# Moving the per-batch run count and part of the attention key/value preparation from VectorE to ScalarE in the edge-sorting phase

A Trainium2 kernel in raw Bass, reviewed for correctness before it was run.

## The reference

~~~python
import numpy as np
import jax
import jax.numpy as jnp
def _softmax(x, axis=-1):
    return jax.nn.softmax(x, axis=axis)
def _gelu(x):
    return jax.nn.gelu(x, approximate=True)
def _silu(x):
    return jax.nn.silu(x)
def _sigmoid(x):
    return jax.nn.sigmoid(x)
def _layernorm(x, axis=-1, eps=1e-05):
    m = jnp.mean(x, axis=axis, keepdims=True)
    v = jnp.var(x, axis=axis, keepdims=True)
    return (x - m) / jnp.sqrt(v + eps)
def _scatter_add(tgt, idx, src, axis=0):
    return tgt.at[idx].add(src)
def _segment_sum(src, seg, n):
    return jax.ops.segment_sum(src, seg, n)
kernel_name = 'mk_gps_d1_gnn_r8_f39080'
def setup_inputs(seed: int=0):
    np.random.seed(seed)
    _w = jnp.asarray
    def _rec_inputs():
        import jax
        import jax.numpy as jnp
        _gk = jax.random.key(seed)
        x = -0.0003713 + 1 * jax.random.normal(jax.random.fold_in(_gk, 1), (6250, 256), jnp.float32)
        src = jax.random.randint(jax.random.fold_in(_gk, 2), (200000,), 0, 6250, jnp.int32)
        dst = jnp.minimum((6250 * jax.random.uniform(jax.random.fold_in(_gk, 3), (200000,)) ** 2.0).astype(jnp.int32), 49999)
        _o = jnp.argsort(dst, stable=True)
        src = src[_o]
        dst = dst[_o]
        edge_weight = jax.random.uniform(jax.random.fold_in(_gk, 12), (200000,), jnp.float32, 0.0, 0.999999)
        return (x, src, dst, edge_weight)
    x, src, dst, edge_weight = _rec_inputs()
    def _L0_gnn_setup():
        import jax, jax.numpy as jnp
        import numpy as np
        N_NODES = 6250
        N_EDGES = 100000
        D = 256
        key = jax.random.key(seed)
        k1, k2, k3, k4, k5, k6 = jax.random.split(key, 6)
        x = jax.random.normal(k1, (N_NODES, D), dtype=jnp.float32)
        edge_row = jax.random.randint(k2, (N_EDGES,), 0, N_NODES, dtype=jnp.int32)
        edge_col = jax.random.randint(k3, (N_EDGES,), 0, N_NODES, dtype=jnp.int32)
        edge_val = jax.random.uniform(k4, (N_EDGES,), dtype=jnp.float32)
        stdv = 1.0 / np.sqrt(D)
        weight = jax.random.uniform(k5, (D, D), minval=-stdv, maxval=stdv, dtype=jnp.float32)
        bias = jax.random.uniform(k6, (D,), minval=-stdv, maxval=stdv, dtype=jnp.float32)
        return {'x': x, 'edge_row': edge_row, 'edge_col': edge_col, 'edge_val': edge_val, 'weight': weight, 'bias': bias}
    _L0_gnn_all = _L0_gnn_setup()
    _L0_gnn_in = {k: v for k, v in _L0_gnn_all.items() if k in ('weight', 'bias')}
    del _L0_gnn_all
    def _L0_mix_setup():
        import jax, jax.numpy as jnp
        import numpy as np
        D_MODEL = 256
        NHEAD = 8
        D_HEAD = D_MODEL // NHEAD
        DIM_FF = 1024
        B, L = (4, 2048)
        LN_EPS = 1e-05
        def _layernorm(x, g, b):
            mu = jnp.mean(x, axis=-1, keepdims=True)
            var = jnp.mean((x - mu) ** 2, axis=-1, keepdims=True)
            return (x - mu) * jax.lax.rsqrt(var + LN_EPS) * g + b
        def _phi(x):
            return jnp.where(x > 0, x + 1.0, jnp.exp(x))
        key = jax.random.key(seed)
        ks = jax.random.split(key, 16)
        s_in = 1.0 / np.sqrt(D_MODEL)
        s_ff = 1.0 / np.sqrt(DIM_FF)
        inp = {'x': jax.random.normal(ks[0], (B, L, D_MODEL), dtype=jnp.float32), 'Wq': jax.random.normal(ks[1], (D_MODEL, D_MODEL), dtype=jnp.float32) * s_in, 'bq': jnp.zeros((D_MODEL,), jnp.float32), 'Wk': jax.random.normal(ks[2], (D_MODEL, D_MODEL), dtype=jnp.float32) * s_in, 'bk': jnp.zeros((D_MODEL,), jnp.float32), 'Wv': jax.random.normal(ks[3], (D_MODEL, D_MODEL), dtype=jnp.float32) * s_in, 'bv': jnp.zeros((D_MODEL,), jnp.float32), 'Wo': jax.random.normal(ks[4], (D_MODEL, D_MODEL), dtype=jnp.float32) * s_in, 'bo': jnp.zeros((D_MODEL,), jnp.float32), 'W1': jax.random.normal(ks[5], (D_MODEL, DIM_FF), dtype=jnp.float32) * s_in, 'b1': jnp.zeros((DIM_FF,), jnp.float32), 'W2': jax.random.normal(ks[6], (DIM_FF, D_MODEL), dtype=jnp.float32) * s_ff, 'b2': jnp.zeros((D_MODEL,), jnp.float32), 'ln1_g': jnp.ones((D_MODEL,), jnp.float32), 'ln1_b': jnp.zeros((D_MODEL,), jnp.float32), 'ln2_g': jnp.ones((D_MODEL,), jnp.float32), 'ln2_b': jnp.zeros((D_MODEL,), jnp.float32)}
        return inp
    _L0_mix_all = _L0_mix_setup()
    _L0_mix_in = {k: v for k, v in _L0_mix_all.items() if k in ('Wq', 'bq', 'Wk', 'bk', 'Wv', 'bv', 'Wo', 'bo', 'W1', 'b1', 'W2', 'b2', 'ln1_g', 'ln1_b', 'ln2_g', 'ln2_b')}
    del _L0_mix_all
    def _L0_ffn_setup():
        import jax, jax.numpy as jnp
        import numpy as np
        E = 8
        K = 2
        D = 256
        H = 512
        DOUT = 256
        EPS = 1e-05
        key = jax.random.key(seed)
        ks = jax.random.split(key, 9)
        s = 0.02
        return {'x': jax.random.normal(ks[0], (4, 1024, D), jnp.float32), 'gamma': 1.0 + 0.05 * jax.random.normal(ks[1], (D,), jnp.float32), 'beta': 0.05 * jax.random.normal(ks[2], (D,), jnp.float32), 'Wr': 0.01 * jax.random.normal(ks[3], (D, E), jnp.float32), 'br': jnp.zeros((E,), jnp.float32), 'W1': s * jax.random.normal(ks[4], (E, D, H), jnp.float32), 'b1': s * jax.random.normal(ks[5], (E, H), jnp.float32), 'W2': s * jax.random.normal(ks[6], (E, H, DOUT), jnp.float32), 'b2': s * jax.random.normal(ks[7], (E, DOUT), jnp.float32)}
    _L0_ffn_all = _L0_ffn_setup()
    _L0_ffn_in = {k: v for k, v in _L0_ffn_all.items() if k in ('gamma', 'beta', 'Wr', 'br', 'W1', 'b1', 'W2', 'b2')}
    del _L0_ffn_all
    return {'x': x, 'src': src, 'dst': dst, 'edge_weight': edge_weight, 'L0_gnn_weight': _L0_gnn_in['weight'], 'L0_gnn_bias': _L0_gnn_in['bias'], 'L0_mix_Wq': _L0_mix_in['Wq'], 'L0_mix_bq': _L0_mix_in['bq'], 'L0_mix_Wk': _L0_mix_in['Wk'], 'L0_mix_bk': _L0_mix_in['bk'], 'L0_mix_Wv': _L0_mix_in['Wv'], 'L0_mix_bv': _L0_mix_in['bv'], 'L0_mix_Wo': _L0_mix_in['Wo'], 'L0_mix_bo': _L0_mix_in['bo'], 'L0_mix_W1': _L0_mix_in['W1'], 'L0_mix_b1': _L0_mix_in['b1'], 'L0_mix_W2': _L0_mix_in['W2'], 'L0_mix_b2': _L0_mix_in['b2'], 'L0_mix_ln1_g': _L0_mix_in['ln1_g'], 'L0_mix_ln1_b': _L0_mix_in['ln1_b'], 'L0_mix_ln2_g': _L0_mix_in['ln2_g'], 'L0_mix_ln2_b': _L0_mix_in['ln2_b'], 'L0_ffn_gamma': _L0_ffn_in['gamma'], 'L0_ffn_beta': _L0_ffn_in['beta'], 'L0_ffn_Wr': _L0_ffn_in['Wr'], 'L0_ffn_br': _L0_ffn_in['br'], 'L0_ffn_W1': _L0_ffn_in['W1'], 'L0_ffn_b1': _L0_ffn_in['b1'], 'L0_ffn_W2': _L0_ffn_in['W2'], 'L0_ffn_b2': _L0_ffn_in['b2']}
def reference(x, src, dst, edge_weight, L0_gnn_weight, L0_gnn_bias, L0_mix_Wq, L0_mix_bq, L0_mix_Wk, L0_mix_bk, L0_mix_Wv, L0_mix_bv, L0_mix_Wo, L0_mix_bo, L0_mix_W1, L0_mix_b1, L0_mix_W2, L0_mix_b2, L0_mix_ln1_g, L0_mix_ln1_b, L0_mix_ln2_g, L0_mix_ln2_b, L0_ffn_gamma, L0_ffn_beta, L0_ffn_Wr, L0_ffn_br, L0_ffn_W1, L0_ffn_b1, L0_ffn_W2, L0_ffn_b2):
    import jax
    import jax.numpy as jnp
    def _L0_gnn_ref(x, edge_row, edge_col, edge_val, weight, bias):
        import jax, jax.numpy as jnp
        import numpy as np
        N_NODES = 6250
        N_EDGES = 100000
        D = 256
        support = x @ weight
        msgs = edge_val[:, None] * support[edge_col]
        agg = jax.ops.segment_sum(msgs, edge_row, num_segments=N_NODES)
        return jax.nn.relu(agg + bias + x)
    def _L0_mix_ref(x, Wq, bq, Wk, bk, Wv, bv, Wo, bo, W1, b1, W2, b2, ln1_g, ln1_b, ln2_g, ln2_b):
        import jax, jax.numpy as jnp
        import numpy as np
        D_MODEL = 256
        NHEAD = 8
        D_HEAD = D_MODEL // NHEAD
        DIM_FF = 1024
        B, L = (4, 2048)
        LN_EPS = 1e-05
        def _layernorm(x, g, b):
            mu = jnp.mean(x, axis=-1, keepdims=True)
            var = jnp.mean((x - mu) ** 2, axis=-1, keepdims=True)
            return (x - mu) * jax.lax.rsqrt(var + LN_EPS) * g + b
        def _phi(x):
            return jnp.where(x > 0, x + 1.0, jnp.exp(x))
        Bq, Lq, _ = x.shape
        q = (x @ Wq + bq).reshape(Bq, Lq, NHEAD, D_HEAD)
        k = (x @ Wk + bk).reshape(Bq, Lq, NHEAD, D_HEAD)
        v = (x @ Wv + bv).reshape(Bq, Lq, NHEAD, D_HEAD)
        q_phi = _phi(q)
        k_phi = _phi(k)
        kv = jnp.einsum('blhd,blhe->bhde', k_phi, v)
        k_sum = k_phi.sum(axis=1)
        z = 1.0 / (jnp.einsum('blhd,bhd->blh', q_phi, k_sum) + 1e-06)
        out = jnp.einsum('blhd,bhde,blh->blhe', q_phi, kv, z)
        out = out.reshape(Bq, Lq, D_MODEL) @ Wo + bo
        x = _layernorm(x + out, ln1_g, ln1_b)
        ff = jax.nn.relu(x @ W1 + b1) @ W2 + b2
        x = _layernorm(x + ff, ln2_g, ln2_b)
        return x
    def _L0_ffn_ref(x, gamma, beta, Wr, br, W1, b1, W2, b2):
        import jax, jax.numpy as jnp
        import numpy as np
        E = 8
        K = 2
        D = 256
        H = 512
        DOUT = 256
        EPS = 1e-05
        mu = jnp.mean(x, axis=-1, keepdims=True)
        var = jnp.mean(jnp.square(x - mu), axis=-1, keepdims=True)
        xn = (x - mu) * jax.lax.rsqrt(var + EPS) * gamma + beta
        logits = jnp.einsum('bsd,de->bse', xn, Wr) + br
        top_vals, top_idx = jax.lax.top_k(logits, K)
        w = jax.nn.softmax(top_vals, axis=-1)
        w_full = jnp.einsum('bsk,bske->bse', w, jax.nn.one_hot(top_idx, E, dtype=w.dtype))
        y = jnp.zeros(x.shape[:-1] + (DOUT,), x.dtype)
        for e in range(E):
            h = jax.nn.gelu(jnp.einsum('bsd,dh->bsh', xn, W1[e]) + b1[e], approximate=False)
            y_e = jnp.einsum('bsh,hd->bsd', h, W2[e]) + b2[e]
            y = y + y_e * w_full[..., e, None]
        return y
    xn = _layernorm(x, axis=-1)
    x = x + _L0_gnn_ref(xn, src, dst, edge_weight, L0_gnn_weight, L0_gnn_bias) + _L0_mix_ref(xn[None], L0_mix_Wq, L0_mix_bq, L0_mix_Wk, L0_mix_bk, L0_mix_Wv, L0_mix_bv, L0_mix_Wo, L0_mix_bo, L0_mix_W1, L0_mix_b1, L0_mix_W2, L0_mix_b2, L0_mix_ln1_g, L0_mix_ln1_b, L0_mix_ln2_g, L0_mix_ln2_b)[0]
    x = x + _L0_ffn_ref(_layernorm(x, axis=-1)[None], L0_ffn_gamma, L0_ffn_beta, L0_ffn_Wr, L0_ffn_br, L0_ffn_W1, L0_ffn_b1, L0_ffn_W2, L0_ffn_b2)[0]
    return x
_drawn_inputs = setup_inputs
def setup_inputs(seed=0):
    import zlib
    import numpy as np
    out = dict(_drawn_inputs(seed))
    spreads = {'L0_mix_bq': (0.0, 2.0),
     'L0_mix_bk': (0.0, 2.0),
     'L0_mix_bv': (0.0, 0.1),
     'L0_mix_bo': (0.0, 0.1),
     'L0_mix_b1': (0.0, 0.376),
     'L0_mix_b2': (0.0, 0.274),
     'L0_mix_ln1_g': (1.0, 0.2),
     'L0_mix_ln1_b': (0.0, 0.1),
     'L0_mix_ln2_g': (1.0, 0.2),
     'L0_mix_ln2_b': (0.0, 0.1),
     'L0_ffn_br': (0.0, 0.409)}
    factors = {'L0_gnn_bias': 6.044,
     'L0_mix_Wq': 8.0,
     'L0_mix_Wk': 8.0,
     'L0_mix_Wv': 8.0,
     'L0_ffn_gamma': 8.0,
     'L0_ffn_beta': 8.0,
     'L0_ffn_Wr': 4.198,
     'L0_ffn_W1': 2.955,
     'L0_ffn_b1': 22.764,
     'L0_ffn_W2': 2.87,
     'L0_ffn_b2': 21.729}
    for name, (base, spread) in spreads.items():
        noise = np.random.default_rng([zlib.crc32(name.encode()), seed]).standard_normal(out[name].shape)
        drawn = base * np.exp(spread * noise) if base else spread * noise
        out[name] = jnp.asarray(drawn.astype(out[name].dtype))
    for name, factor in factors.items():
        out[name] = (out[name] * factor).astype(out[name].dtype)
    return out
~~~

## The kernel before

This version passed the check below.

Parts that the change does not touch are left out, as marked.

~~~python
import concourse.bass as bass
from concourse import mybir
from contextlib import ExitStack
F32 = mybir.dt.float32
BF16 = mybir.dt.bfloat16
F16 = mybir.dt.float16
F32R = mybir.dt.float32r
I32 = mybir.dt.int32
U32 = mybir.dt.uint32
ALU = mybir.AluOpType
ACT = mybir.ActivationFunctionType
AX = mybir.AxisListType.X
ds = bass.ds
P = 128
N = 6250
NE = 200000
D = 256
KC = D // P
NH = 8
DH = D // NH
FF = 1024
FC = FF // P
E = 8
H = 512
HC = H // P
EPS = 1e-5
NB = -(-N // P)
LASTN = N - (NB - 1) * P
GB = 4
FULL = NB // GB
assert NB == FULL * GB + 1
EDGE_COLS = NE // P
TAILE = NE - P * EDGE_COLS
JT = 7
CH = 8
STREAMS = 2
BATCH = JT * CH
NQ = -(-(EDGE_COLS + 1) // BATCH)
ECP = NQ * BATCH
PAIRS = NQ // 2
assert NQ == 2 * PAIRS and PAIRS == FULL + 2
NOWHERE = 60 * P
RUN = 16
KP = 104
NF = 6
RECW = 8
assert (JT * P + NB * (RUN - 1)) // RUN <= KP
DUP = JT
MROWS = NB + DUP
assert MROWS == 56
ROOM = STREAMS * (RUN - 1)
GT = 2
GS = GT * P
HALF_G = 4
HT = HALF_G * GT
NG = (NE + NB * (ROOM + GS - 1)) // GS
WIN = 8
SLOTS = -(-NG // (2 * HALF_G)) * 2
NG = SLOTS * HALF_G
BODY = 2 * WIN
BODIES = SLOTS // BODY
REST = SLOTS - BODIES * BODY
assert BODIES == FULL + 1 and REST == 2
WT = WIN * HT
NWIN = 2 * BODIES + 1
NSLOT = NG * GS
CARRY = 2 * HALF_G
assert NG // 2 <= 512
ZERO_DMAS = 16
assert NSLOT * RECW % (P * ZERO_DMAS) == 0
ZW0 = NSLOT * RECW // (P * ZERO_DMAS)
DUMP = 2048
assert KP * RUN <= DUMP
TOPK = 2
CAP = NB * P + P
NTILE = (TOPK * NB * P + E * (P - 1)) // P
ZW = D + E + 4
TOK = D + E
RING = 4
TILE_STEPS = (NTILE - 2) // RING - 1
SLACK = 2
# ... lines 82 to 100 left out
def over_turns(eng, chain, first, last, per, body):
    if chain is not None:
        chain.turn(0, 0)
    with eng.Fori(first, last) as i:
        if chain is not None:
            chain.off, chain.k = i * per - first * per, 0
        body(i)
        if chain is not None:
            chain.end_turn(per)
    if chain is not None:
        chain.after(last - first, per)
def over_sort(eng, chain, per, body):
    body(0, GB, GB, False)
    over_turns(eng, chain, 1, FULL - 1, per, lambda i: body(i, GB, GB, True))
    body(FULL - 1, GB, 1, True)
    body(FULL, 1, 0, True)
    body(FULL + 1, 0, 0, False)
def over_bodies(eng, chain, per, body):
    body(0, 0, GB, GB, BODY)
    over_turns(eng, chain, 1, FULL - 1, per, lambda n: body(n, GB, GB, GB, BODY))
    body(FULL - 1, GB, GB, 1, BODY)
    body(FULL, GB, 1, 0, BODY)
    body(FULL + 1, 1, 0, 0, REST)
KEPT_CREDIT = 1
SORT_SEQ = 42
BODY_SEQ = 16
def program(nc, x, src, dst, edge_weight, gnn_w, gnn_b, Wq, bq, Wk, bk, Wv, bv, Wo, bo,
            W1, b1, W2, b2, ln1_g, ln1_b, ln2_g, ln2_b, gamma, beta, Wr, br, eW1, eb1, eW2, eb2, out):
    support = nc.dram_tensor("support", (NB * P, D), F32).ap()
    slots = nc.dram_tensor("slots", (NSLOT + STREAMS * DUMP, RECW), BF16).ap()
    xnb = nc.dram_tensor("xnb", (NB * P, D), F32).ap()
    resid = nc.dram_tensor("resid", (NB * P, D), F32).ap()
    agg = nc.dram_tensor("agg", (NB * P, D), F32).ap()
    routed = nc.dram_tensor("routed", (E * CAP + P, ZW), F32).ap()
    total = nc.dram_tensor("total", (CAP, D), F32).ap()
    ctx = ExitStack()
    with ctx:
        def sem(name):
            return ctx.enter_context(nc.semaphore(name))
        def alloc(stack, name, shape, dt=F32):
            return stack.enter_context(nc.sbuf_tensor(name, shape, dt))
# ... lines 142 to 145 left out
        ps = [ctx.enter_context(nc.psum_tensor(f"ps{i}", [P, 512], F32)) for i in range(8)]
# ... lines 147 to 189 left out
        piece = alloc(sorting, "piece", [P, JT, KP, CH], BF16)
        spread = alloc(sorting, "spread", [P, JT, RUN, NF, CH], BF16)
        onehot = [alloc(sorting, f"onehot{k}", [P, JT, NB, CH], BF16) for k in range(2)]
        place = alloc(sorting, "place", [P, JT, RUN, CH], BF16)
        same = alloc(sorting, "same", [P, JT, JT, CH], BF16)
        rec = [alloc(sorting, f"rec{k}", [P, CH, RUN, RECW], BF16) for k in range(2)]
        st_pos = [alloc(sorting, f"st_pos{k}", [P, CH], I32) for k in range(2)]
        tot = alloc(sorting, "tot", [P, STREAMS, NB])
# ... lines 198 to 200 left out
        runs = alloc(sorting, "runs", [P, CH + STREAMS, NB + 1])
        nrun = alloc(sorting, "nrun", [P, CH, NB + 1], I32)
        first = alloc(sorting, "first", [P, CH, NB + 1])
        shift = alloc(sorting, "shift", [P, CH, NB + 1])
        reach = alloc(sorting, "reach", [P, CH, NB + 1])
        top_shift = alloc(sorting, "top_shift", [P, CH])
        rank = alloc(sorting, "rank", [P, NB, CH], F16)
        pos_i = alloc(sorting, "pos_i", [P, BATCH], I32)
        low_i = alloc(sorting, "low_i", [P, BATCH], I32)
        low_b = alloc(sorting, "low_b", [P, BATCH], BF16)
        high_b = alloc(sorting, "high_b", [P, BATCH], BF16)
        xin = alloc(sorting, "xin", [P, GB, D])
        xn1 = alloc(sorting, "xn1", [P, GB, D])
        xnT1 = alloc(sorting, "xnT1", [P, KC, GB * P])
        kraw = alloc(sorting, "kraw", [P, 2, D])
        kneg = alloc(sorting, "kneg", [P, 2, D])
        kphi = alloc(sorting, "kphi", [P, 2, D])
        vaug = alloc(sorting, "vaug", [P, 2, KC, P + 4])
        sup_sb = alloc(sorting, "sup_sb", [P, GB, D])
        sorting.close()
        keep = alloc(early, "keep", [P, NG])
        dest_i = alloc(early, "dest_i", [P, NG], I32)
        raws = [alloc(early, f"raws{a}", [P, WIN * HALF_G, GT, RECW], BF16) for a in range(2)]
        t_dst = [alloc(early, f"t_dst{a}", [P, WT], I32) for a in range(2)]
        t_low = [alloc(early, f"t_low{a}", [P, WT]) for a in range(2)]
        t_w = [alloc(early, f"t_w{a}", [P, WT]) for a in range(2)]
        rows = [alloc(early, f"rows{h}", [P, HT, D]) for h in range(2)]
        hot = [alloc(early, f"hot{h}", [P, HT, P]) for h in range(2)]
        carry = alloc(early, "carry", [P, CARRY, D])
# ... lines 230 to 247 left out
        R = alloc(early, "R", [P, NB + 1, D])
# ... lines 249 to 320 left out
        oh_done = sem("oh_done")
        oh_read = sem("oh_read")
        tot_done = sem("tot_done")
        gspan_done = sem("gspan_done")
        gcol_done = sem("gcol_done")
        idx_done = sem("idx_done")
        t1v_done = sem("t1v_done")
        op_done = sem("op_done")
        sorted_ = sem("sorted")
        rec_done = sem("rec_done")
        var_done = sem("var_done")
        std_done = sem("std_done")
        xn_done = sem("xn_done")
        tr_done = sem("tr_done")
        trc_done = sem("trc_done")
        kv_done = sem("kv_done")
        kv_read = sem("kv_read")
        kneg_done = sem("kneg_done")
        kexp_done = sem("kexp_done")
        kphi_done = sem("kphi_done")
        acc_done = sem("acc_done")
        sup_done = sem("sup_done")
        sup_read = sem("sup_read")
        sup_stored = sem("sup_stored")
        kvacc_done = sem("kvacc_done")
        kvbd_done = sem("kvbd_done")
        iota_done = sem("iota_done")
        flags_done = sem("flags_done")
        flags_summed = sem("flags_summed")
        dest_done = sem("dest_done")
# ... lines 351 to 425 left out
        MIXW_DMAS = 18
        LATE_DMAS = 4
        SCAT_ALL = NQ * CH // STREAMS * 16
        STORES = 16 * (FULL + 1)
        block = ctx.enter_context(nc.Block())
        @block.sync
        def _(sp):
# ... lines 433 to 447 left out
            for n, a in enumerate((bo, b2, ln1_g, ln1_b, ln2_g, ln2_b, gnn_b)):
                sp.dma_start(row_b[:, n, :], a.partition_broadcast(P)).then_inc(mixw_in, 16)
            sp.dma_start(bkv_b[:, 0:D], bk.partition_broadcast(P)).then_inc(mixw_in, 16)
            sp.dma_start(bkv_b[:, D:2 * D], bv.partition_broadcast(P)).then_inc(mixw_in, 16)
            with nc.allow_non_contiguous_dma(reason="bias columns, a few kilobytes"):
                sp.dma_start(bq_col[:, :], bq.rearrange("(c p) -> p c", p=P)).then_inc(mixw_in, 16)
# ... lines 454 to 472 left out
            sp.dma_start(xnb[0:GB * P, :].rearrange("(t p) d -> p t d", p=P), xb2[:, :, :]).then_inc(xnb_stored, 16)
            def body(n, prev, cur, nxt, count):
                if nxt:
                    sp.wait_ge(xn2_done, n + 1)
# ... lines 477 to 504 left out
            FIRST = 2 * GB
# ... lines 506 to 564 left out
        def _(pool):
# ... lines 566 to 616 left out
            pool.iota(iota_g, [[1, NG]], base=0, channel_multiplier=0, allow_small_or_imprecise_dtypes=True).then_inc(iota_done, 1)
            def body(n, prev, cur, nxt, count):
                for s in range(count):
                    a, h = s // WIN % 2, s % 2
# ... lines 621 to 671 left out
        def _(pe):
# ... lines 673 to 678 left out
            def add_counts(i):
                for k in range(2):
                    pe.wait_ge(oh_done, i * 2 + (k + 1))
                    for j in range(JT):
                        last = pe.matmul(counts, lhsT=ones_bf[:, :], rhs=flat(k, j), start=False, stop=False, skip_group_check=True)
                    last.then_inc(oh_read, 1)
            over_turns(pe, None, 0, PAIRS, 0, add_counts)
            pe.matmul(counts, lhsT=zeros[:, 0:P], rhs=zeros[:, 0:NB * CH], start=False, stop=True).then_inc(tot_done, 1)
# ... lines 687 to 697 left out
            def ranks(q, k):
                pe.wait_ge(oh_done, q + (NQ + 1))
                if not (isinstance(q, int) and q == 0):
                    pe.wait_ge(t1v_done, q)
                for j in range(JT):
                    pe.matmul(ps[0][:, 0:NB * CH], lhsT=ones_bf[:, :], rhs=flat(k, j), start=(j == 0), stop=(j == JT - 1))
                for j in range(JT):
                    last = pe.matmul(ps[1][:, 0:NB * CH], lhsT=tri_bf[:, :], rhs=flat(k, j), start=(j == 0), stop=(j == JT - 1))
                last.then_inc(oh_read, 1)
            def sort(q, k):
                pe.wait_ge(op_done, q + 1)
                for c in range(CH):
                    half, o = c // (CH // 2), c % (CH // 2) * (RUN * NF)
                    if o == 0 and not (isinstance(q, int) and q == 0):
                        pe.wait_ge(rec_done, q * 2 + (half - 1))
                    for j in range(JT):
                        last = pe.matmul(ps[2 + half][0:KP, o:o + RUN * NF], lhsT=piece[:, j, :, c], rhs=spread[:, j, :, :, c],
                                         start=(j == 0), stop=(j == JT - 1))
                    if c % (CH // 2) == CH // 2 - 1:
                        last.then_inc(sorted_, 1)
            def products(i, j):
                if j == 0:
                    pe.wait_ge(trc_done, i + 1)
                if j or not (isinstance(i, int) and i == 0):
                    pe.wait_ge(kv_read, i * GB + j)
                    pe.wait_ge(sup_read, i * GB + j)
                for c in range(KC):
                    last = pe.matmul(ps[6][:, :], lhsT=xnT1[:, c, j * P:(j + 1) * P], rhs=wkv_sb[:, c, :],
                                     start=(c == 0), stop=(c == KC - 1))
                last.then_inc(kv_done, 1)
                for c in range(KC):
                    last = pe.matmul(ps[7][:, 0:D], lhsT=xnT1[:, c, j * P:(j + 1) * P], rhs=wg_sb[:, c, :],
                                     start=(c == 0), stop=(c == KC - 1))
                last.then_inc(sup_done, 1)
            def accumulate(i, j, nb):
                n = P if nb == GB else LASTN
                pe.wait_ge(kphi_done, i * GB + (j + 1))
                for c in range(KC):
                    last = pe.matmul(ps[5][:, c * (P + 4):c * (P + 4) + P + 1], lhsT=kphi[0:n, j % 2, c * P:(c + 1) * P],
                                     rhs=vaug[0:n, j % 2, c, 0:P + 1], start=False, stop=False, skip_group_check=True)
                last.then_inc(acc_done, 1)
            def turn(i, nb):
                pe.wait_ge(xn_done, i + 1)
                if not (isinstance(i, int) and i == 0):
                    pe.wait_ge(sup_read, i * GB)
                transposes(nb, xn1, (4, 7), tr_done)
                products(i, 0)
            def pair(i, nb, nxt, owed):
                ranks(i * 2 + 1, 1)
                if owed:
# ... lines 748 to 753 left out
                sort(i * 2, 0)
                if nb or nxt:
                    ranks(i * 2 + 2, 0)
                if nb > 1:
# ... lines 758 to 788 left out
            def query(n, nb):
                T = nb * P
# ... lines 791 to 796 left out
            def attention(n, nb, prev):
                T = nb * P
# ... lines 799 to 812 left out
            def hidden(n, nb, chunks):
                T = nb * P
# ... lines 815 to 823 left out
            def contracted(n, j, nb):
# ... lines 825 to 829 left out
                if j == nb - 1:
                    last.then_inc(ff2_done, 1)
            def body(n, prev, cur, nxt, count):
                for s in range(count):
                    sum_half(n, s)
# ... lines 835 to 934 left out
        def _(act):
# ... lines 936 to 939 left out
            def copy_transposed(n, nb, banks, wait, to, done):
                T = nb * P
                act.wait_ge(wait, n + 1)
                for c in range(KC):
                    last = act.activation(to[:, c, 0:T], ps[banks[c]][:, 0:T], ACT.Copy)
                last.then_inc(done, 1)
            def pack(q, k):
                for half in range(2):
                    act.wait_ge(sorted_, q * 2 + (half + 1))
                    if half == 0 and not (isinstance(q, int) and q < 2):
                        for s in range(STREAMS):
                            act.wait_ge(scattered[s], q * (16 * CH // STREAMS) - 16 * CH // STREAMS)
                    act.activation(rec[k][0:KP, half * (CH // 2):(half + 1) * (CH // 2), :, 0:NF],
                                   ps[2 + half][0:KP, 0:CH // 2 * RUN * NF].rearrange("p (c r f) -> p c r f", r=RUN, f=NF),
                                   ACT.Copy).then_inc(rec_done, 1)
            def keys(i, j):
                act.wait_ge(kneg_done, i * GB + (j + 1))
                act.activation(kneg[:, j % 2, :], kneg[:, j % 2, :], ACT.Exp).then_inc(kexp_done, 1)
            def take(i, j, nb):
                act.wait_ge(sup_done, i * GB + (j + 1))
                if j == 0 and not (isinstance(i, int) and i == 0):
                    act.wait_ge(sup_stored, i * 16)
                act.activation(sup_sb[:, j, :], ps[7][:, 0:D], ACT.Copy).then_inc(sup_read, 1)
                if j == nb - 1:
                    act.wait_ge(sup_read, i * GB + nb)
                    act.dma_start(support[ds(i * (GB * P), nb * P), :].rearrange("(t p) d -> p t d", p=P),
                                  sup_sb[:, 0:nb, :]).then_inc(sup_stored, 16)
            def deviate(i, nb):
                act.wait_ge(var_done, i + 1)
                act.activation(frs[:, 0:nb], fmv[:, 0:nb, 1], ACT.Sqrt, bias=eps_col[:, 0:1]).then_inc(std_done, 1)
            def pair(i, nb, nxt, owed):
                if nb:
                    keys(i, 0)
                if not (isinstance(i, int) and i == 0):
                    pack(i * 2 - 1, 1)
                if nb > 1:
                    take(i, 1, nb)
                    keys(i, 1)
                    take(i, 2, nb)
                    keys(i, 2)
                pack(i * 2, 0)
                if nxt:
                    deviate(i + 1, nxt)
                if nb > 1:
                    take(i, 3, nb)
                    keys(i, 3)
                if nxt:
                    copy_transposed(i + 1, nxt, (4, 7), tr_done, xnT1, trc_done)
                    take(i + 1, 0, nxt)
            deviate(0, GB)
            copy_transposed(0, GB, (4, 7), tr_done, xnT1, trc_done)
            take(0, 0, GB)
            over_sort(act, None, 0, pair)
            pack(NQ - 1, 1)
            act.wait_ge(dest_done, 1)
            act.sem_inc(sum_kept, KEPT_CREDIT)
            def keep_sums(n, s):
                for q in range(HALF_G):
                    c = s % 2 * HALF_G + q
                    g = n * (BODY * HALF_G) + (s * HALF_G + q)
                    where = act.value_load(dest_i[0:1, ds(g, 1)], min_val=0, max_val=NB)
                    act.wait_ge(sum_kept, g + KEPT_CREDIT)
                    act.wait_ge(carried, g + 1)
                    act.activation(R[:, ds(where, 1), :].rearrange("p a d -> p (a d)"), carry[:, c, :],
                                   ACT.Copy).then_inc(sum_kept, 1)
            def body(n, prev, cur, nxt, count):
                for s in range(count):
                    keep_sums(n, s)
                    if prev and s == 0:
                        act.wait_ge(var2_done, n)
                        act.activation(frs[:, 0:prev], fmv[:, 0:prev, 1], ACT.Sqrt, bias=eps_col[:, 0:1]).then_inc(std2_done, 1)
                    if cur and s == 1:
                        for hh in range(KC):
                            act.wait_ge(qneg_done, n * KC + (hh + 1))
                            act.activation(qneg[:, hh, 0:cur * P], qneg[:, hh, 0:cur * P], ACT.Exp).then_inc(qexp_done, 1)
                    if cur and s == 6:
                        act.wait_ge(var1_done, n + 1)
                        act.activation(grs[:, 0:cur], gmv[:, 0:cur, 1], ACT.Sqrt, bias=eps_col[:, 0:1]).then_inc(std1_done, 1)
                    if cur and s == 8:
                        copy_transposed(n, cur, (6, 7), trh_done, hT, trhc_done)
                    if cur and 9 <= s < 12:
                        for f in ((0, 1, 2), (3, 4, 5), (6, 7))[s - 9]:
                            act.wait_ge(ff1_done, n * FC + (f + 1))
                            act.activation(uT[:, f, 0:cur * P], ps[4 + f % 2][:, 0:cur * P], ACT.Relu,
                                           bias=b1_col[:, f:f + 1]).then_inc(relu_done, 1)
                    if nxt and s == 15:
                        copy_transposed(n + 1, nxt, (4, 5), tr2_done, xnT, trc2_done)
            copy_transposed(0, GB, (4, 5), tr2_done, xnT, trc2_done)
            over_bodies(act, None, 0, body)
            def high_parts(e):
                for n in range(2):
                    act.activation(w_all[:, e, 0, n, :], stage[:, 2 * (e % 2) + n, :], ACT.Copy).then_inc(whi_done, 1)
            def turned(g, nb):
                T = nb * P
# ... lines 1034 to 1044 left out
            for g in range(FULL + 1):
# ... lines 1046 to 1048 left out
                act.wait_ge(gap_done, g + 1)
                act.activation(gw[:, 0:GB if g < FULL else 1, 1], gw[:, 0:GB if g < FULL else 1, 0], ACT.Exp).then_inc(exp_done, 1)
                if nxt:
                    turned(g + 1, nxt)
# ... lines 1053 to 1055 left out
            def z_high(i, s):
                q = s % 2
                act.wait_ge(tz_done, i + 1)
                act.wait_ge(up_done, i + (SLACK - 1))
                act.activation(z_s[0][q][:, :, :].rearrange("p c t -> p (c t)"), ps[7 * q][:, 0:D], ACT.Copy).then_inc(thi_done, 1)
            def h_high(i, s):
                q = s % 2
                act.wait_ge(th_done, i + (1 + SLACK))
                act.wait_ge(down_done, i + (SLACK - 1))
                act.activation(h_s[0][q], ps[3 + q][:, :], ACT.Copy).then_inc(hhi_done, 1)
            def gelu(i, s):
                q = s % 2
# ... lines 1068 to 1085 left out
        def _(dve):
# ... lines 1087 to 1098 left out
            def flag(q, k, n):
                if not (isinstance(n, int) and n < 2):
                    dve.wait_ge(oh_read, n - 1)
                dve.tensor_tensor(out=onehot[k][:, :, :, :],
                                  in0=bkt[:, ds(q * BATCH, BATCH)].rearrange("p (j c) -> p j c", c=CH)[:, :, None, :].to_broadcast([P, JT, NB, CH]),
# ... lines 1104 to 1119 left out
            seq(dve.tensor_tensor(out=gcount[:, :], in0=tot[:, 0, :], in1=tot[:, 1, :], op=ALU.add))
            seq(dve.tensor_scalar(out=gint[:, :], in0=gcount[:, :], scalar1=float(ROOM + GS - 1), scalar2=None, op0=ALU.add))
            seq(dve.tensor_scalar(out=gint[:, :], in0=gint[:, :], scalar1=GS.bit_length() - 1, scalar2=None, op0=ALU.logical_shift_right))
            seq(dve.tensor_copy(out=gcount[:, :], in_=gint[:, :]))
# ... lines 1124 to 1126 left out
            dve.tensor_scalar(out=gspan[:, 2, :], in0=gspan[:, 0, :], scalar1=-1.0, scalar2=None, op0=ALU.add).then_inc(gspan_done, 1)
            dve.wait_ge(consts, 2)
            seq(dve.tensor_scalar(out=runs[:, 0, 0:NB], in0=gspan[:, 1, :], scalar1=float(GS), scalar2=None, op0=ALU.mult))
            seq(dve.scalar_tensor_tensor(out=runs[:, 1, 0:NB], in0=tot[:, 0, :], scalar=float(RUN - 1), in1=runs[:, 0, 0:NB],
                                         op0=ALU.add, op1=ALU.add))
            dve.wait_ge(gcol_done, 1)
            dve.tensor_copy(out=gcol[0:NB, 0:3], in_=ps[6][0:NB, 0:3])
            def bcast3(a, shape):
                return a.to_broadcast(shape)
            def locate(q, k):
                cnt = ps[0][:, 0:NB * CH].rearrange("p (b c) -> p c b", c=CH)
                dve.wait_ge(oh_read, q + (NQ + 1))
                seq(dve.tensor_scalar(out=nrun[:, :, 1:NB + 1], in0=cnt, scalar1=float(RUN - 1), scalar2=None, op0=ALU.add))
                seq(dve.tensor_scalar(out=nrun[:, :, 1:NB + 1], in0=nrun[:, :, 1:NB + 1], scalar1=RUN.bit_length() - 1,
                                      scalar2=None, op0=ALU.logical_shift_right), apart=True)
                dve.tensor_tensor_scan(out=first[:, :, :].rearrange("p c b -> p (c b)"),
                                       data0=fresh[:, :, :].rearrange("p c b -> p (c b)"),
                                       data1=nrun[:, :, :].rearrange("p c b -> p (c b)"), initial=0.0, op0=ALU.mult, op1=ALU.add)
                for c in range(0, CH, STREAMS):
                    seq(dve.tensor_tensor(out=runs[:, c + STREAMS:c + 2 * STREAMS, 0:NB], in0=runs[:, c:c + STREAMS, 0:NB],
                                          in1=cnt[:, c:c + STREAMS, :], op=ALU.add))
                dve.scalar_tensor_tensor(out=rank[:, :, :], in0=first[:, :, 0:NB].rearrange("p c b -> p b c"), scalar=float(RUN),
                                         in1=ps[1][:, 0:NB * CH].rearrange("p (b c) -> p b c", c=CH),
                                         op0=ALU.mult, op1=ALU.add).then_inc(t1v_done, 1)
                seq(dve.scalar_tensor_tensor(out=shift[:, :, :], in0=first[:, :, :], scalar=-float(RUN), in1=runs[:, 0:CH, :],
                                             op0=ALU.mult, op1=ALU.add))
                dve.tensor_copy(out=runs[:, 0:STREAMS, 0:NB], in_=runs[:, CH:CH + STREAMS, 0:NB])
                seq(dve.scalar_tensor_tensor(out=reach[:, :, :], in0=first[:, :, :], scalar=k16[:, 0:1], in1=shift[:, :, :],
                                             op0=ALU.is_le, op1=ALU.mult))
                seq(dve.tensor_reduce(out=top_shift[:, :], in_=reach[:, :, :], axis=AX, op=ALU.max))
                if not (isinstance(q, int) and q < 2):
                    for s in range(STREAMS):
                        dve.wait_ge(scattered[s], q * (16 * CH // STREAMS) - 16 * CH // STREAMS)
                dve.tensor_scalar(out=st_pos[k][:, :], in0=top_shift[:, :], scalar1=k16[:, 1:2], scalar2=None,
                                  op0=ALU.add).then_inc(idx_done, 1)
            def position(q, k):
                b3 = bkt[:, ds(q * BATCH, BATCH)].rearrange("p (j c) -> p j c", c=CH)
                dve.tensor_tensor(out=same[:, :, :, :], in0=b3[:, :, None, :].to_broadcast([P, JT, JT, CH]),
                                  in1=b3[:, None, :, :].to_broadcast([P, JT, JT, CH]), op=ALU.is_equal)
                dve.wait_ge(t1v_done, q + 1)
                seq(dve.tensor_tensor(out=marks[:, :, 0:NB, :], in0=onehot[k][:, :, :, :],
                                      in1=rank[:, None, :, :].to_broadcast([P, JT, NB, CH]), op=ALU.mult))
# ... lines 1169 to 1177 left out
            def spread_out(q, k):
# ... lines 1179 to 1181 left out
                seq(dve.tensor_tensor(out=place[:, :, :, :], in0=low3.to_broadcast([P, JT, RUN, CH]),
                                      in1=iota_r[:, None, :, :].to_broadcast([P, JT, RUN, CH]), op=ALU.is_equal))
                dve.tensor_tensor(out=piece[:, :, :, :], in0=high3.to_broadcast([P, JT, KP, CH]),
                                  in1=iota_k[:, None, :, :].to_broadcast([P, JT, KP, CH]), op=ALU.is_equal)
                for f in range(NF):
                    value = fields[:, f, ds(q * BATCH, BATCH)].rearrange("p (j c) -> p j c", c=CH)[:, :, None, :]
                    last = dve.tensor_tensor(out=spread[:, :, :, f, :], in0=place[:, :, :, :],
                                             in1=value.to_broadcast([P, JT, RUN, CH]), op=ALU.mult)
                last.then_inc(op_done, 1)
            def moments(source, nb, m, done):
# ... lines 1192 to 1197 left out
            def normalise(i, nb):
                dve.wait_ge(std_done, i + 1)
                seq(dve.reciprocal(out=frs[:, 0:nb], in_=frs[:, 0:nb]))
                dve.tensor_copy(out=mv[:, ds(i * GB, nb), :], in_=fmv[:, 0:nb, :])
                dve.tensor_copy(out=rstd[:, ds(i * GB, nb)], in_=frs[:, 0:nb])
                if not (isinstance(i, int) and i == 0):
                    dve.wait_ge(tr_done, i)
                for j in range(nb):
                    last = dve.tensor_scalar(out=xn1[:, j, :], in0=xin[:, j, :], scalar1=fmv[:, j, 0:1], scalar2=frs[:, j:j + 1],
                                             op0=ALU.subtract, op1=ALU.mult)
                last.then_inc(xn_done, 1)
            def keys(i, j):
                dve.wait_ge(kv_done, i * GB + (j + 1))
                if j >= 2 or not (isinstance(i, int) and i == 0):
                    dve.wait_ge(acc_done, i * GB + (j - 1))
                seq(dve.tensor_tensor(out=kraw[:, j % 2, :], in0=ps[6][:, 0:D], in1=bkv_b[:, 0:D], op=ALU.add))
                dve.tensor_scalar(out=kneg[:, j % 2, :], in0=kraw[:, j % 2, :], scalar1=0.0, scalar2=None,
                                  op0=ALU.min).then_inc(kneg_done, 1)
                dve.tensor_tensor(out=vaug[:, j % 2, :, 0:P], in0=ps[6][:, D:2 * D].rearrange("p (c e) -> p c e", c=KC),
                                  in1=bkv_b[:, D:2 * D].rearrange("p (c e) -> p c e", c=KC), op=ALU.add).then_inc(kv_read, 1)
            def phi(i, j):
                dve.wait_ge(kexp_done, i * GB + (j + 1))
                dve.scalar_tensor_tensor(out=kphi[:, j % 2, :], in0=kraw[:, j % 2, :], scalar=0.0, in1=kneg[:, j % 2, :],
                                         op0=ALU.max, op1=ALU.add).then_inc(kphi_done, 1)
            def pair(i, nb, nxt, owed):
                flag(i * 2 + 1, 1, i * 2 + (NQ + 1))
                if owed:
                    phi(i - 1, GB - 1)
                locate(i * 2, 0)
                if nb:
                    keys(i, 0)
                position(i * 2, 0)
                spread_out(i * 2, 0)
                if nb:
                    phi(i, 0)
                if nb > 1:
                    keys(i, 1)
                if nb or nxt:
                    flag(i * 2 + 2, 0, i * 2 + (NQ + 2))
                locate(i * 2 + 1, 1)
                if nb > 1:
                    phi(i, 1)
                    keys(i, 2)
                position(i * 2 + 1, 1)
# ... lines 1242 to 1245 left out
                if nb > 1:
                    phi(i, 2)
                    keys(i, 3)
                if nxt:
                    normalise(i + 1, nxt)
            dve.wait_ge(mixw_in, 16 * MIXW_DMAS)
            flag(0, 0, NQ)
            dve.wait_ge(x_in, 16)
            moments(xin, GB, fmv, var_done)
            normalise(0, GB)
            over_sort(dve, seq, SORT_SEQ, pair)
            dve.wait_ge(kvacc_done, 1)
            for c in range(KC):
                o = c * (P + 4)
                dve.tensor_tensor(out=kvbd[:, c, :], in0=ps[5][:, o:o + P], in1=blockones[:, :], op=ALU.mult)
                seq(dve.tensor_copy(out=ksum[:, c:c + 1], in_=ps[5][:, o + P:o + P + 1]))
            for c in range(KC):
                last = dve.tensor_scalar(out=ksel[:, c, :], in0=blockones[:, :], scalar1=ksum[:, c:c + 1], scalar2=None, op0=ALU.mult)
            last.then_inc(kvbd_done, 1)
            def wide(row, nb):
                return row_b[:, row:row + 1, :].to_broadcast([P, nb, D])
            def convert(w, a, groups):
                n = groups * GT
                flat = raws[a][:, 0:groups, :, :].rearrange("p g t c -> p (g t) c")
                if isinstance(w, int):
                    dve.wait_ge(raw_in[a], w // 2 * 16 + 16)
                else:
                    dve.wait_ge(raw_in[a], w * 8 + (16 - 8 * a))
                seq(dve.tensor_tensor(out=t_w[a][:, 0:n], in0=flat[:, :, 3], in1=flat[:, :, 4], op=ALU.add))
                dve.tensor_tensor(out=t_w[a][:, 0:n], in0=t_w[a][:, 0:n], in1=flat[:, :, 5], op=ALU.add)
                dve.tensor_copy(out=t_low[a][:, 0:n], in_=flat[:, :, 2])
                seq(dve.scalar_tensor_tensor(out=t_dst[a][:, 0:n], in0=flat[:, :, 0], scalar=float(P), in1=flat[:, :, 1],
                                             op0=ALU.mult, op1=ALU.add))
                dve.sem_inc(conv_done, 1)
            def select(n, s, first_one):
                a, h = s // WIN % 2, s % 2
                if not first_one:
                    dve.wait_ge(summed, n * (BODY * HALF_G) + (s - 1) * HALF_G)
                for k in range(HT):
# ... lines 1285 to 1311 left out
            def queries(n, nb):
                T = nb * P
                dve.wait_ge(q_done, n + 1)
                for hh in range(KC):
                    dve.tensor_scalar(out=qneg[:, hh, 0:T], in0=ps[4 + hh][:, 0:T], scalar1=bq_col[:, hh:hh + 1], scalar2=0.0,
                                      op0=ALU.add, op1=ALU.min).then_inc(qneg_done, 1)
                    last = dve.tensor_scalar(out=qphi[:, hh, 0:T], in0=ps[4 + hh][:, 0:T], scalar1=bq_col[:, hh:hh + 1], scalar2=0.0,
                                             op0=ALU.add, op1=ALU.max)
# ... lines 1320 to 1324 left out
            def weigh_heads(n, nb, step):
                T = nb * P
# ... lines 1327 to 1343 left out
            def layer_norm(n, nb, t, m, r, std_ready, rows_gb, to):
# ... lines 1345 to 1353 left out
                return last
            def body(n, prev, cur, nxt, count):
                for s in range(count):
                    if s + 1 < count or cur:
# ... lines 1358 to 1407 left out
            for half in range(2):
# ... lines 1409 to 1412 left out
                seq(dve.tensor_tensor(out=dest_f[:, cols], in0=dest_f[:, cols], in1=is_last, op=ALU.mult))
            dve.tensor_scalar(out=dest_i[:, :], in0=dest_f[:, :], scalar1=float(NB), scalar2=None, op0=ALU.add).then_inc(dest_done, 1)
            dve.wait_ge(dest_done, 1)
            over_bodies(dve, seq, BODY_SEQ, body)
# ... lines 1417 to 1423 left out
            def read(g, nb):
# ... lines 1425 to 1427 left out
                dve.scalar_tensor_tensor(out=y[k][:, 0:nb, :], in0=xb[:, 0:nb, :], scalar=0.0, in1=y[k][:, 0:nb, :],
                                         op0=ALU.max, op1=ALU.add).then_inc(v_done, 1)
                wait_apart(dve, v_done, g + 1, dve_passed)
                for j in range(nb):
# ... lines 1432 to 1530 left out
            dve.tensor_scalar(out=row_i[:, :], in0=tile_r[:, :], scalar1=float(E * CAP), scalar2=None, op0=ALU.min)
            dve.tensor_scalar(out=expert_i[:, :], in0=tile_e[:, :], scalar1=float(E - 1), scalar2=None, op0=ALU.min).then_inc(map_done, 1)
            dve.wait_ge(map_done, 1)
            def z_low(i, s, added):
# ... lines 1535 to 1541 left out
            def h_low(i, s):
                q = s % 2
                dve.wait_ge(hhi_done, i + 1)
                dve.tensor_tensor(out=h_s[1][q], in0=ps[3 + q][:, :], in1=h_s[0][q].bitcast(F32), op=ALU.subtract).then_inc(hlo_done, 1)
            def bias(i, s):
                q = s % 2
                e = dve.value_load(expert_i[0:1, ds(i, 1)], min_val=0, max_val=E - 1)
# ... lines 1549 to 1584 left out
_OUT = ("out", (N, D))
_NAMES = ["x", "src", "dst", "edge_weight", "L0_gnn_weight", "L0_gnn_bias", "L0_mix_Wq", "L0_mix_bq", "L0_mix_Wk",
# ... lines 1587 to 1589 left out
def kernel(**inputs):
# ... lines 1591 to 1595 left out
    for name in _NAMES:
        a = np.ascontiguousarray(inputs[name])
        arrays["in_" + name] = a
        args.append(nc.dram_tensor("in_" + name, a.shape, mybir.dt.from_np(a.dtype), kind="ExternalInput").ap())
    out = nc.dram_tensor(_OUT[0], _OUT[1], F32, kind="ExternalOutput").ap()
# ... lines 1601 to 1604 left out
~~~

## The change

The change shortens VectorE's work in the sort loop by giving ScalarE the PSUM evacuation of the bucket counts (`count`), the copy of V into `vaug`, and the relu part of the key feature map. The feature map becomes `min(exp(k), 1) + relu(k)`, so VectorE needs one add for `kraw` and one fused operation for `kphi`. The V bias no longer goes through every tile; it is added once after the loop as `ksum * bv` on the accumulated KV matrix. New semaphores `counted`, `kraw_done` and `v_read` replace `kv_read` and `kneg_done`, and `SORT_SEQ` drops to match.

~~~diff
--- before.py
+++ after.py
@@ -121,9 +121,9 @@
     body(FULL - 1, GB, GB, 1, BODY)
     body(FULL, GB, 1, 0, BODY)
     body(FULL + 1, 1, 0, 0, REST)
 KEPT_CREDIT = 1
-SORT_SEQ = 42
+SORT_SEQ = 36
 BODY_SEQ = 16
 def program(nc, x, src, dst, edge_weight, gnn_w, gnn_b, Wq, bq, Wk, bk, Wv, bv, Wo, bo,
             W1, b1, W2, b2, ln1_g, ln1_b, ln2_g, ln2_b, gamma, beta, Wr, br, eW1, eb1, eW2, eb2, out):
     support = nc.dram_tensor("support", (NB * P, D), F32).ap()
@@ -213,8 +213,9 @@
         xn1 = alloc(sorting, "xn1", [P, GB, D])
         xnT1 = alloc(sorting, "xnT1", [P, KC, GB * P])
         kraw = alloc(sorting, "kraw", [P, 2, D])
         kneg = alloc(sorting, "kneg", [P, 2, D])
+        krelu = alloc(sorting, "krelu", [P, 2, D])
         kphi = alloc(sorting, "kphi", [P, 2, D])
         vaug = alloc(sorting, "vaug", [P, 2, KC, P + 4])
         sup_sb = alloc(sorting, "sup_sb", [P, GB, D])
         sorting.close()
@@ -333,10 +334,11 @@
         xn_done = sem("xn_done")
         tr_done = sem("tr_done")
         trc_done = sem("trc_done")
         kv_done = sem("kv_done")
-        kv_read = sem("kv_read")
-        kneg_done = sem("kneg_done")
+        kraw_done = sem("kraw_done")
+        v_read = sem("v_read")
+        counted = sem("counted")
         kexp_done = sem("kexp_done")
         kphi_done = sem("kphi_done")
         acc_done = sem("acc_done")
         sup_done = sem("sup_done")
@@ -718,9 +720,10 @@
             def products(i, j):
                 if j == 0:
                     pe.wait_ge(trc_done, i + 1)
                 if j or not (isinstance(i, int) and i == 0):
-                    pe.wait_ge(kv_read, i * GB + j)
+                    pe.wait_ge(kraw_done, i * GB + j)
+                    pe.wait_ge(v_read, i * GB + j)
                     pe.wait_ge(sup_read, i * GB + j)
                 for c in range(KC):
                     last = pe.matmul(ps[6][:, :], lhsT=xnT1[:, c, j * P:(j + 1) * P], rhs=wkv_sb[:, c, :],
                                      start=(c == 0), stop=(c == KC - 1))
@@ -731,8 +734,9 @@
                 last.then_inc(sup_done, 1)
             def accumulate(i, j, nb):
                 n = P if nb == GB else LASTN
                 pe.wait_ge(kphi_done, i * GB + (j + 1))
+                pe.wait_ge(v_read, i * GB + (j + 1))
                 for c in range(KC):
                     last = pe.matmul(ps[5][:, c * (P + 4):c * (P + 4) + P + 1], lhsT=kphi[0:n, j % 2, c * P:(c + 1) * P],
                                      rhs=vaug[0:n, j % 2, c, 0:P + 1], start=False, stop=False, skip_group_check=True)
                 last.then_inc(acc_done, 1)
@@ -951,11 +955,22 @@
                             act.wait_ge(scattered[s], q * (16 * CH // STREAMS) - 16 * CH // STREAMS)
                     act.activation(rec[k][0:KP, half * (CH // 2):(half + 1) * (CH // 2), :, 0:NF],
                                    ps[2 + half][0:KP, 0:CH // 2 * RUN * NF].rearrange("p (c r f) -> p c r f", r=RUN, f=NF),
                                    ACT.Copy).then_inc(rec_done, 1)
+            def count(q):
+                act.wait_ge(oh_read, q + (NQ + 1))
+                if not (isinstance(q, int) and q == 0):
+                    act.wait_ge(t1v_done, q)
+                act.activation(nrun[:, :, 1:NB + 1], ps[0][:, 0:NB * CH].rearrange("p (b c) -> p c b", c=CH), ACT.Copy,
+                               bias=float(RUN - 1)).then_inc(counted, 1)
             def keys(i, j):
-                act.wait_ge(kneg_done, i * GB + (j + 1))
-                act.activation(kneg[:, j % 2, :], kneg[:, j % 2, :], ACT.Exp).then_inc(kexp_done, 1)
+                act.wait_ge(kv_done, i * GB + (j + 1))
+                if j >= 2 or not (isinstance(i, int) and i == 0):
+                    act.wait_ge(acc_done, i * GB + (j - 1))
+                act.activation(vaug[:, j % 2, :, 0:P], ps[6][:, D:2 * D].rearrange("p (c e) -> p c e", c=KC), ACT.Copy).then_inc(v_read, 1)
+                act.wait_ge(kraw_done, i * GB + (j + 1))
+                act.activation(kneg[:, j % 2, :], kraw[:, j % 2, :], ACT.Exp)
+                act.activation(krelu[:, j % 2, :], kraw[:, j % 2, :], ACT.Relu).then_inc(kexp_done, 1)
             def take(i, j, nb):
                 act.wait_ge(sup_done, i * GB + (j + 1))
                 if j == 0 and not (isinstance(i, int) and i == 0):
                     act.wait_ge(sup_stored, i * 16)
@@ -971,22 +986,26 @@
                 if nb:
                     keys(i, 0)
                 if not (isinstance(i, int) and i == 0):
                     pack(i * 2 - 1, 1)
+                count(i * 2 + 1)
                 if nb > 1:
                     take(i, 1, nb)
                     keys(i, 1)
                     take(i, 2, nb)
                     keys(i, 2)
                 pack(i * 2, 0)
+                if nb or nxt:
+                    count(i * 2 + 2)
                 if nxt:
                     deviate(i + 1, nxt)
                 if nb > 1:
                     take(i, 3, nb)
                     keys(i, 3)
                 if nxt:
                     copy_transposed(i + 1, nxt, (4, 7), tr_done, xnT1, trc_done)
                     take(i + 1, 0, nxt)
+            count(0)
             deviate(0, GB)
             copy_transposed(0, GB, (4, 7), tr_done, xnT1, trc_done)
             take(0, 0, GB)
             over_sort(act, None, 0, pair)
@@ -1135,9 +1154,9 @@
                 return a.to_broadcast(shape)
             def locate(q, k):
                 cnt = ps[0][:, 0:NB * CH].rearrange("p (b c) -> p c b", c=CH)
                 dve.wait_ge(oh_read, q + (NQ + 1))
-                seq(dve.tensor_scalar(out=nrun[:, :, 1:NB + 1], in0=cnt, scalar1=float(RUN - 1), scalar2=None, op0=ALU.add))
+                dve.wait_ge(counted, q + 1)
                 seq(dve.tensor_scalar(out=nrun[:, :, 1:NB + 1], in0=nrun[:, :, 1:NB + 1], scalar1=RUN.bit_length() - 1,
                                       scalar2=None, op0=ALU.logical_shift_right), apart=True)
                 dve.tensor_tensor_scan(out=first[:, :, :].rearrange("p c b -> p (c b)"),
                                        data0=fresh[:, :, :].rearrange("p c b -> p (c b)"),
@@ -1207,19 +1226,15 @@
                                              op0=ALU.subtract, op1=ALU.mult)
                 last.then_inc(xn_done, 1)
             def keys(i, j):
                 dve.wait_ge(kv_done, i * GB + (j + 1))
+                dve.tensor_tensor(out=kraw[:, j % 2, :], in0=ps[6][:, 0:D], in1=bkv_b[:, 0:D], op=ALU.add).then_inc(kraw_done, 1)
+            def phi(i, j):
+                dve.wait_ge(kexp_done, i * GB + (j + 1))
                 if j >= 2 or not (isinstance(i, int) and i == 0):
                     dve.wait_ge(acc_done, i * GB + (j - 1))
-                seq(dve.tensor_tensor(out=kraw[:, j % 2, :], in0=ps[6][:, 0:D], in1=bkv_b[:, 0:D], op=ALU.add))
-                dve.tensor_scalar(out=kneg[:, j % 2, :], in0=kraw[:, j % 2, :], scalar1=0.0, scalar2=None,
-                                  op0=ALU.min).then_inc(kneg_done, 1)
-                dve.tensor_tensor(out=vaug[:, j % 2, :, 0:P], in0=ps[6][:, D:2 * D].rearrange("p (c e) -> p c e", c=KC),
-                                  in1=bkv_b[:, D:2 * D].rearrange("p (c e) -> p c e", c=KC), op=ALU.add).then_inc(kv_read, 1)
-            def phi(i, j):
-                dve.wait_ge(kexp_done, i * GB + (j + 1))
-                dve.scalar_tensor_tensor(out=kphi[:, j % 2, :], in0=kraw[:, j % 2, :], scalar=0.0, in1=kneg[:, j % 2, :],
-                                         op0=ALU.max, op1=ALU.add).then_inc(kphi_done, 1)
+                dve.scalar_tensor_tensor(out=kphi[:, j % 2, :], in0=kneg[:, j % 2, :], scalar=1.0, in1=krelu[:, j % 2, :],
+                                         op0=ALU.min, op1=ALU.add).then_inc(kphi_done, 1)
             def pair(i, nb, nxt, owed):
                 flag(i * 2 + 1, 1, i * 2 + (NQ + 1))
                 if owed:
                     phi(i - 1, GB - 1)
@@ -1256,10 +1271,12 @@
             over_sort(dve, seq, SORT_SEQ, pair)
             dve.wait_ge(kvacc_done, 1)
             for c in range(KC):
                 o = c * (P + 4)
-                dve.tensor_tensor(out=kvbd[:, c, :], in0=ps[5][:, o:o + P], in1=blockones[:, :], op=ALU.mult)
                 seq(dve.tensor_copy(out=ksum[:, c:c + 1], in_=ps[5][:, o + P:o + P + 1]))
+                seq(dve.scalar_tensor_tensor(out=kvbd[:, c, :], in0=bkv_b[:, D + c * P:D + (c + 1) * P], scalar=ksum[:, c:c + 1],
+                                             in1=ps[5][:, o:o + P], op0=ALU.mult, op1=ALU.add))
+                dve.tensor_tensor(out=kvbd[:, c, :], in0=kvbd[:, c, :], in1=blockones[:, :], op=ALU.mult)
             for c in range(KC):
                 last = dve.tensor_scalar(out=ksel[:, c, :], in0=blockones[:, :], scalar1=ksum[:, c:c + 1], scalar2=None, op0=ALU.mult)
             last.then_inc(kvbd_done, 1)
             def wide(row, nb):
~~~

## The check

The check is the build for the chip, then a run in the instruction-level simulator with its race detector on. The run must end, and the outputs must be finite and agree with the reference within bounds. The ways it can end:

A. it passes
B. a data race: two accesses to the same memory (SBUF, PSUM or DRAM) that nothing orders, a PSUM bank conflict among them
C. a semaphore race: a wait that different increments can meet, or an increment or clear that is not ordered with a wait and can change what the wait sees
D. deadlock or hang: instructions wait on each other for ever, whether the build finds the cycle, the simulator stops, or the run times out
E. NaN or inf turns up in an output or on the way
F. wrong values: finite, but they differ from the reference by more than the check allows
G. a read of memory that was never written or still holds another tile's data, or an access out of bounds
H. the build refuses the kernel: no space, an operand or instruction that the hardware rules do not allow, or a check of the builder such as low-precision accumulation
I. the chip stops the program with an error

## The review, before the run

**`ps[6]`, least trusted.** `products` fills one [P, 512] fp32 tensor, exactly one 2 KiB bank. K is in columns 0:256 and V in 256:512.
- VectorE `keys` waits only on `kv_done >= i*GB+j+1`, then reads `ps[6][:, 0:D]`.
- ScalarE `keys` waits on the same `kv_done` value and on `acc_done`, then reads `ps[6][:, D:2 * D]`. Its `act.wait_ge(kraw_done, ...)` comes after that read.
- VectorE never waits on `v_read`, so no path orders the two reads.
- The bytes are disjoint, but the bank and all four quadrants are shared. The Trainium skill's "PSUM — Partial Sum Buffer" page says a ScalarE read against a VectorE read of one bank and quadrant collides, even at disjoint columns.
- In the sort loop the old code read this bank from VectorE alone. The exposure recurs on all 49 tiles.
- Moving the V copy below the `kraw_done` wait would close it. What remains uncertain is whether the detector counts read against read.

**`ps[0]`, safe.** `count(q)` waits `oh_read >= q+NQ+1`. VectorE reads `cnt` only after `counted >= q+1`. PE's `ranks(q)` waits `t1v_done >= q`, which follows `counted >= q`.

**`nrun`, safe.** `count(q)` overwrites it after `t1v_done >= q`. The `rank` instruction that raises it follows the scan that reads `nrun`. Any constant initialisation precedes `count(0)` through VectorE's `consts` wait, `oh_done` and `ranks(0)`. Counts are small integers, so the int32 conversion is exact.

**`kraw`, `kneg`, `krelu`, safe.** `keys(i,j)` on VectorE follows `phi` of the preceding tile, which waited `kexp_done`. ScalarE rewrites `kneg` and `krelu` only after `acc_done >= i*GB+j-1`, which follows the `phi` that read the slot.

**`vaug`, `kphi`, safe.** Both writers wait for the accumulate two tiles back. `accumulate` waits `kphi_done` and `v_read`. `products` waits `kraw_done` and `v_read` at `i*GB+j` before refilling `ps[6]`. The owed `phi(i-1, 3)` waits `(i-1)*4+2`, which is correct.

**Counts, safe.** `count` runs in order 0..27: once before the loop, then 2i+1 and 2i+2, with the final 2i+2 skipped by `if nb or nxt`. Each new semaphore has one incrementer. Per steady turn the chain loses one `seq` in each of two `locate` calls and one in each of four `keys` calls, so 42 − 6 = 36.

**Deadlock.** Inside the loop, `count(2i+1)` needs `ranks(2i+1)`, first in PE's pair, and `locate(2i)`. `count(2i+2)` needs `locate(2i+1)`, which needs the earlier count. No cycle appears. In the prologue, `count(0)` precedes `deviate(0, GB)`, so PE must issue `ranks(0, 0)` before `turn(0, GB)`. Those lines are not shown; VectorE's order, `flag(0, 0, NQ)` before `normalise`, suggests it does.

**Memory.** `krelu` adds 2 KiB per partition and shifts `kphi`, `vaug` and `sup_sb` under the later overlays. `bkv_b` is now read after the sort loop. If it lives in the `sorting` stack, an overlay writer must wait for `kvbd_done`; its allocation is not shown. Space looks sufficient, since the later `early` set with `R` appears larger.

**Numerics, safe.** For k > 0 the map gives 1 + k, otherwise exp(k). Keys have a spread near 8, so the maximum is about 50 and exp stays finite in fp32. The bias fold uses matching chunks: `ksum[:, c]` times `bkv_b[:, D + c*P:]`, added before the `blockones` mask. The dependent steps are sequenced.

**Build.** `ACT.Copy` with an immediate bias and an int32 output fits the activation formula. `scalar_tensor_tensor` has one PSUM tensor input.

Chances: A 33%, B 50%, C 2%, D 7%, E 1%, F 2%, G 1%, H 3%, I 1%.

Forecast: B

## The result

The version failed with a data race.

~~~text
PsumBankConflict: PSUM bank conflict (core 0): Activation READ(ps6) and the earlier DVE READ(ps6) both use PSUM bank 6, partitions 0-31, and nothing orders them: the earlier instruction is DVE instruction #86 and engine Activation is only synchronized with DVE instructions through #72. Two engines may not access one 2048-byte PSUM bank within the same 32-partition quadrant at the same time, reads included and whether or not their bytes overlap (here partitions 0-127 on DVE and 0-127 on Activation): the bank is one single-ported RAM per partition and the hardware does not arbitrate. On trn2 the NEFF runs to completion and NRT reports TRAINIUM_NC_ERROR_TYPE_PSUM_COLLISION (NRT_EXEC_COMPLETED_WITH_ERR, code 1004), a colliding read can return corrupted data and a colliding Activation or DVE write is mostly dropped; measured for every pairing of a PE write, an Activation read or write and a DVE read or write in one block, clean across quadrants and across banks. Order the two with a semaphore wait, or put them on different banks. (neuron-cc's scheduler fences such pairs, in a pass concourse does not run; Tile serializes the accesses to each PSUM bank.)
Prior Instruction I-13665 : DVE TensorTensor wait:S[kv_done]>=1 out=[dt.float32@kraw_set:[[512, 128], [1, 256]]] in=[dt.float32@ps6_set:[[512, 128], [1, 256]], dt.float32@bkv_b_set:[[512, 128], [1, 256]]] op=AluOpType.add  update:S[kraw_done]++1
Current Instruction I-7705 : ACT Activation wait:S[kv_done]>=1 out=[dt.float32@vaug_set:[[528, 128], [132, 2], [1, 128]]] in=[dt.float32@ps6_set+256:[[512, 128], [1, 256]], 0, 1, 0] func=ActivationFunctionType.Copy  update:S[v_read]++1
~~~

## The repair

A later version passed the same check. Against the failing version:

~~~diff
--- before.py
+++ after.py
@@ -957,23 +957,22 @@
                                    ps[2 + half][0:KP, 0:CH // 2 * RUN * NF].rearrange("p (c r f) -> p c r f", r=RUN, f=NF),
                                    ACT.Copy).then_inc(rec_done, 1)
             def count(q):
                 act.wait_ge(oh_read, q + (NQ + 1))
                 if not (isinstance(q, int) and q == 0):
                     act.wait_ge(t1v_done, q)
                 act.activation(nrun[:, :, 1:NB + 1], ps[0][:, 0:NB * CH].rearrange("p (b c) -> p c b", c=CH), ACT.Copy,
                                bias=float(RUN - 1)).then_inc(counted, 1)
             def keys(i, j):
-                act.wait_ge(kv_done, i * GB + (j + 1))
                 if j >= 2 or not (isinstance(i, int) and i == 0):
                     act.wait_ge(acc_done, i * GB + (j - 1))
+                act.wait_ge(kraw_done, i * GB + (j + 1))
                 act.activation(vaug[:, j % 2, :, 0:P], ps[6][:, D:2 * D].rearrange("p (c e) -> p c e", c=KC), ACT.Copy).then_inc(v_read, 1)
-                act.wait_ge(kraw_done, i * GB + (j + 1))
                 act.activation(kneg[:, j % 2, :], kraw[:, j % 2, :], ACT.Exp)
                 act.activation(krelu[:, j % 2, :], kraw[:, j % 2, :], ACT.Relu).then_inc(kexp_done, 1)
             def take(i, j, nb):
                 act.wait_ge(sup_done, i * GB + (j + 1))
                 if j == 0 and not (isinstance(i, int) and i == 0):
                     act.wait_ge(sup_stored, i * 16)
                 act.activation(sup_sb[:, j, :], ps[7][:, 0:D], ACT.Copy).then_inc(sup_read, 1)
                 if j == nb - 1:
                     act.wait_ge(sup_read, i * GB + nb)
~~~

## Why

`products` fills `ps[6]` with one matmul group. K lands in columns 0:256 and V in 256:512, so one [P, 512] fp32 tensor fills one 2 KiB bank. Before the change VectorE alone read that bank during the sorting phase. The change splits the reads between two engines:

- VectorE `keys` waits `dve.wait_ge(kv_done, i * GB + (j + 1))` and reads `ps[6][:, 0:D]`.
- ScalarE `keys` waits the same value, `act.wait_ge(kv_done, i * GB + (j + 1))`, and reads `ps[6][:, D:2 * D]`.

ScalarE's `act.wait_ge(kraw_done, ...)` stood after its read, and VectorE never waits on `v_read`. PE's single increment therefore released both readers, and nothing ordered them.

The printed waits, `S[kv_done]>=1`, make `i * GB + (j + 1)` equal 1, so this is i = 0, j = 0. The `acc_done` wait on ScalarE is skipped there by its own `if`.

The gap between the tool's two VectorE numbers can be counted out. Before `keys(0, 0)`, ScalarE runs `count(0)`, `deviate(0, GB)`, `copy_transposed(0, ...)` and `take(0, 0, GB)`. The furthest VectorE point these imply is the end of `normalise(0, GB)`: PE's `turn` waits `xn_done` before the transposes.

After that VectorE issues one `flag` instruction. Then come twelve in `locate(0, 0)`: the shift, the scan, four adds into `runs`, `rank`, `shift`, the copy, `reach`, the reduction and `st_pos`. The `kraw` add follows as the fourteenth. If #72 is the last instruction of `normalise`, that gives #86. The count assumes that waits are not numbered and that `flag` is one instruction, since its end is not printed.

By reading, the fault recurs on later tiles. `acc_done >= i * GB + (j - 1)` reaches back to a tile two earlier. `products` waits `kraw_done` and `v_read` of the previous tile. Neither orders the current tile's two reads. The run stopped at the first.

The repair moves `act.wait_ge(kraw_done, i * GB + (j + 1))` above the V copy. `kraw_done` is incremented by the VectorE add that reads the bank, so ScalarE's read starts only after that add has completed. This is a real ordering and does not merely silence the check.

Dropping `act.wait_ge(kv_done, ...)` is not what cures it. That wait became redundant, because the `kraw` add had itself waited for `kv_done` at the same value. The `acc_done` wait is unchanged; it guards the reuse of the `vaug` slot.

No cycle is added. The `kraw` add does not depend on the V copy of its own tile, and ScalarE waited for `kraw_done` in the same function anyway. The refill of `ps[6]` was already safe through `pe.wait_ge(kraw_done, i * GB + j)` and `pe.wait_ge(v_read, i * GB + j)`.

`count` with `counted`, `krelu`, the new `kphi` formula, the folded V bias in `kvbd` and `SORT_SEQ = 36` have nothing to do with the fault. The repair leaves them as they are and the version passed.

The evidence does not settle whether the two reads would overlap in time on a given tile, or what values they would then return. It also does not show what the serialisation costs.

## On a chip

Yes, whenever the two reads overlap: the Trainium skill's "PSUM — Partial Sum Buffer" page records ScalarE-read against VectorE-read of one bank and quadrant raising `PSUM_COLLISION` even at disjoint columns, with status 1004 and mostly wrong data in the colliding reads. The tool message says the same. This kernel was not shown on a chip, so how often its two reads would coincide is not known.

## The review in hindsight

The review named the fault, the letter and the repair. The deciding step was to compare the two wait lists: both engines wait "the same `kv_done` value", ScalarE's `kraw_done` wait "comes after that read", and "VectorE never waits on `v_read`". It then judged by bank and quadrant instead of by bytes.

Two small flaws remain. That "no path orders the two reads" is stated without tracing what ScalarE already knows of VectorE through `tr_done`, `sup_done` and `acc_done`. In the code shown, that trace stops at `normalise` for the first tile and short of the tile's own `kraw` add afterwards, so the claim holds.

It also lists `acc_done` among ScalarE's waits without noting that the `if` skips it for the first two tiles.

The 33% left for a pass rested on doubt whether the detector counts reads against reads. The page the review cites already treats that pairing as a collision on the chip.

## What to carry to other kernels

When a change hands part of a PSUM tile's evacuation to a second engine, check that the two engines' accesses to each bank and quadrant are ordered, reads against reads included. Disjoint columns do not help. Two consumers released by one producer's semaphore are ordered with the producer but not, by that wait alone, with each other. Make one wait for the increment on the other's own read, before its access and not after it.
